# A change to a kernel

A Trainium2 kernel in Tile for eight cores. Each change is traced through the code before it is run; then its result is given, and at the end why.

## The inputs

From the reference program:

~~~python
kernel_name = 'mk_adaln_d1_jaxref_r4_f7cf9a'
~~~

The reference program's inputs, by name, type and shape, before any split over the cores:

~~~text
L0_attn_x: bfloat16 [4, 1024, 512]
L0_attn_ln1_g: bfloat16 [512]
L0_attn_ln1_b: bfloat16 [512]
L0_attn_ln2_g: bfloat16 [512]
L0_attn_ln2_b: bfloat16 [512]
L0_attn_tm_w: bfloat16 [512]
L0_attn_tm_u: bfloat16 [512]
L0_attn_tm_mu_r: bfloat16 [512]
L0_attn_tm_mu_k: bfloat16 [512]
L0_attn_tm_mu_v: bfloat16 [512]
L0_attn_tm_Wr: bfloat16 [512, 512]
L0_attn_tm_Wk: bfloat16 [512, 512]
L0_attn_tm_Wv: bfloat16 [512, 512]
L0_attn_tm_Wout: bfloat16 [512, 512]
L0_attn_cm_mu_r: bfloat16 [512]
L0_attn_cm_mu_k: bfloat16 [512]
L0_attn_cm_Wr: bfloat16 [512, 512]
L0_attn_cm_Wk: bfloat16 [512, 512]
L0_attn_cm_Wv: bfloat16 [512, 512]
L0_ffn_Wr: bfloat16 [8, 512]
L0_ffn_Wg: bfloat16 [8, 352, 512]
L0_ffn_Wu: bfloat16 [8, 352, 512]
L0_ffn_Wd: bfloat16 [8, 512, 352]
L0_ffn_Wsg: bfloat16 [704, 512]
L0_ffn_Wsu: bfloat16 [704, 512]
L0_ffn_Wsd: bfloat16 [512, 704]
L0_c: bfloat16 [4, 512]
L0_wmod: bfloat16 [512, 3072]
~~~

## The kernel

This version passes the check below. Parts that the changes do not touch are left out, as marked.

~~~python
import concourse.bass as bass
import concourse.tile as tile
from concourse import mybir
from concourse.libnrt import PhysicalAddress
from concourse.replica_groups import get_dma_mask_from_physical, logical_to_physical_core_id
BF = mybir.dt.bfloat16
F16 = mybir.dt.float16
F32 = mybir.dt.float32
I32 = mybir.dt.int32
U16 = mybir.dt.uint16
ALU = mybir.AluOpType
ACTF = mybir.ActivationFunctionType
AXX = mybir.AxisListType.X
ET = mybir.EngineType
AX = ("core_a", "core_b", "hbm")
AB = ("core_a", "core_b")
EPS = 1e-5
# ... lines 18 to 31 left out
def kernel(tc, ins, outs):
# ... lines 33 to 36 left out
    V, S, G, PE, SP = nc.vector, nc.scalar, nc.gpsimd, nc.tensor, nc.sync
    import contextlib
    es = contextlib.ExitStack()
    with es:
        pool = lambda n, b=1: es.enter_context(tc.sbuf_pool(name=n, bufs=b))
        cp, wp, ap_, kp = pool("const"), pool("wts"), pool("act"), pool("work", 2)
        ps = es.enter_context(tc.psum_pool(name="ps", bufs=3))
        pt_cm = tc.psum_pool(name="pt", bufs=1)
        pt = pt_cm.__enter__()
        ep_cm = tc.sbuf_pool(name="early", bufs=1)
# ... lines 47 to 53 stand in the diff
            S.dma_start(out=nat1[:, i, :], in_=A(TW[i])[:, :])
        wm = big(1)[:, 0:4096].rearrange("p (k n) -> p k n", k=4)
        wmod = ins["L0_wmod"][:, :].rearrange("(k p) n -> p k n", p=128)
        S.dma_start(out=wm[:, :, 512:1024], in_=wmod[:, :, 512:1024])
        S.dma_start(out=wm[:, :, 0:512], in_=wmod[:, :, 0:512])
        vrowA = kp.tile([6, 512], BF, tag="r2", name="vrowA")
        vrowB = kp.tile([12, 512], BF, tag="t2", name="vrowB")
        cown = kp.tile([1, 512], BF, tag="z", name="cown")
        xhr = kp.tile([2, 512], BF, tag="z", name="xhr")
        call = kp.tile([4, 512], BF, tag="t2", name="call")
        pid = nc.sync.partition_id()
        SP.dma_start(out=cown[:], in_=ins["L0_c"][bass.ds(pid // 2, 1), :])
        x_sb = ap_.tile([128, 4, 512], BF, name="x_sb")
        xin = A("x")
        for g in range(2):
            SP.dma_start(out=x_sb[:, 2 * g:2 * g + 2, :],
                         in_=xin[0, bass.ds((pid % 2) * 512 + g * 256, 256), :].rearrange("(t p) d -> p t d", p=128))
        SP.dma_start(out=xhr[:], in_=xin[0, bass.ds((pid % 2) * 510, 2), :])
        vecA = ("ln1_g", "ln1_b", "tm_mu_r", "tm_mu_k", "tm_mu_v", "tm_u")
        vecB = ("ln2_g", "ln2_b", "cm_mu_r", "cm_mu_k")
        for i, v in enumerate(vecA):
            SP.dma_start(out=vrowA[i:i + 1, :], in_=A(v)[:].unsqueeze(0))
        for i in range(3, 7):
            SP.dma_start(out=nat1[:, i, :], in_=A(TW[i])[:, :])
        ns = ap_.tile([128, 2052], BF, tag="xa", name="ns")
# ... lines 79 to 87 left out
        natd = ap_.tile([128, 2052], BF, tag="h2T", name="natd")[:, 0:1408].rearrange("p (a n) -> p a n", a=4)
# ... lines 89 to 92 left out
        G.memset(zerob[:], 0.0)
        ident = cp.tile([128, 128], BF, name="ident")
        G.memset(ident[:], 0.0)
        G.affine_select(out=ident[:], in_=ident[:], compare_op=ALU.not_equal, fill=1.0, base=0,
                        pattern=[[-1, 128]], channel_multiplier=1)
        pw = mm()
        warmup = lambda n: [PE.matmul(pw[:, 0:128], zerob[:], zerob[:], start=True, stop=True) for _ in range(n)]
        warmup(30)
        mhalf = cp.tile([128, 8], F32, name="mhalf")
        G.memset(mhalf[:], -0.5)
        onesm = cp.tile([128, 128], F32, name="onesm")
        G.memset(onesm[:], 1.0 / 512)
        mtab = cp.tile([128, 8, 5], F32, name="mtab")
        G.memset(mtab[:], 0.0)
        G.memset(mtab[:, 1:8:2, 0:1], 1.0)
        for b in range(4):
            G.memset(mtab[:, 2 * b:2 * b + 2, 1 + b:2 + b], 1.0)
        masks = cp.tile([128, 5], F32, name="masks")
        SP.dma_start(out=masks[:], in_=mtab[:].rearrange("p a b -> p (a b)")[:, bass.ds(pid * 5, 5)])
        maskc = masks[:, 0:1]
        for i, v in enumerate(vecB):
            SP.dma_start(out=vrowB[i:i + 1, :], in_=A(v)[:].unsqueeze(0))
        SP.dma_start(out=vrowB[4:12, :], in_=Fw("Wr")[:, :])
        onesb = cp.tile([128, 128], BF, name="onesb")
        G.memset(onesb[:], 1.0)
        tri = cp.tile([128, 128], BF, name="tri")
        G.memset(tri[:], 1.0)
        G.affine_select(out=tri[:], in_=tri[:], compare_op=ALU.is_gt, fill=0.0, base=0,
                        pattern=[[1, 128]], channel_multiplier=-1)
        io = lambda t, pat, **kw: G.iota(t, pat, allow_small_or_imprecise_dtypes=True, **kw)
        iota8 = cp.tile([128, 8], F32, name="iota8")
        io(iota8[:], [[1, 8]], base=0, channel_multiplier=0)
        base128 = cp.tile([128, 8], F32, name="base128")
        io(base128[:].rearrange("p (a b) -> p a b", a=4), [[256, 4], [R, 2]], base=0, channel_multiplier=0)
        it16 = cp.tile([128, 8, 16], BF, name="it16")
        io(it16[:], [[0, 8], [1, 16]], base=0, channel_multiplier=0)
        it64 = cp.tile([128, 64], BF, name="it64")
        io(it64[:], [[1, 64]], base=0, channel_multiplier=0)
        val4 = cp.tile([128, 2], F32, name="val4")
        io(val4[:], [[512, 2]], base=0, channel_multiplier=4)
# ... lines 133 to 146 stand in the diff
        src4 = ep.tile([128, 2848], BF, name="src4")
        src5 = ep.tile([128, 1536], BF, name="src5")
        dst1 = wp.tile([128, 8, 768], BF, name="dst1")
        dst2 = wp.tile([128, 8, 1024], BF, name="dst2")
        dst3 = wp.tile([128, 8, 1096], BF, name="dst3")
        dst4 = wp.tile([128, 8, 2848], BF, name="dst4")
        dst5 = wp.tile([128, 8, 1536], BF, name="dst5")
        def src_1():
            p = tp()
            for i in range(3):
                for j in range(2):
                    PE.transpose(p[:, (i * 2 + j) * 128:(i * 2 + j + 1) * 128], nat1[:, i, j * 128:(j + 1) * 128], ident[:])
            S.copy(src1[:].rearrange("p a b -> p (a b)"), p[:, 0:768])
        def src_2():
            p = tp()
            for i in range(4):
                for j in range(2):
                    PE.transpose(p[:, (i * 2 + j) * 128:(i * 2 + j + 1) * 128], nat1[:, 3 + i, j * 128:(j + 1) * 128], ident[:])
            S.copy(src2[:], p[:])
        def src_3():
            p = tp()
            for i in range(2):
                for a in range(4):
                    PE.transpose(p[:, i * 352 + a * 88:i * 352 + (a + 1) * 88], natg[0:88, i, a, :], ident[0:88, 0:88])
            S.copy(src3[:, 0:704], p[:, 0:704])
            p = tp()
            for f, (f0, fn) in enumerate(FT):
                PE.transpose(p[0:fn, f * 128:(f + 1) * 128], natsd[:, f0:f0 + fn], ident[:])
            S.copy(src3[:, 704:960], p[:, 0:256])
            S.copy(src3[0:96, 960:1088], p[0:96, 256:384])
            p = mm()
            for ct in range(2):
                for k in range(4):
                    PE.matmul(p[:, ct * 4:ct * 4 + 4], wms[:, k, ct * 128:(ct + 1) * 128], sc[:, k, 0:4], start=(k == 0), stop=(k == 3))
            S.copy(src3[:, 1088:1096], p[:, 0:8])
        def src_4():
            for i in range(2):
                for k2_ in range(2):
                    p = tp()
                    for kk in range(2):
                        k = k2_ * 2 + kk
                        for a in range(4):
                            PE.transpose(p[:, kk * 352 + a * 88:kk * 352 + (a + 1) * 88], natm[:, i, a, k * 128:(k + 1) * 128], ident[0:88, 0:88])
                    S.copy(src4[:, i * 1408 + k2_ * 704:i * 1408 + (k2_ + 1) * 704], p[:, 0:704])
        def src_5():
            for f, (f0, fn) in enumerate(FT):
                p = tp()
                for dt in range(4):
                    PE.transpose(p[0:fn, dt * 128:(dt + 1) * 128], natd[:, dt, f0:f0 + fn], ident[:])
                S.copy(src5[0:fn, f * 512:(f + 1) * 512], p[0:fn, 0:512])
        G.memset(src3[96:128, 960:1088], 0.0)
        G.memset(src4[:, 2816:2848], 0.0)
        G.memset(src5[96:128, 1024:1536], 0.0)
        warm = cp.tile([128, 1], F32, name="warm")
        S.activation(warm[:], mhalf[:, 0:1], ACTF.Sigmoid)
        src_1()
        ccol = cp.tile([128, 4, 5], F32, name="ccol")
        vcA = cp.tile([128, 4, 6], F32, name="vcA")
# ... lines 205 to 214 stand in the diff
                PE.transpose(pv[:, 4 * k:4 * k + 4], call[:, k * 128:(k + 1) * 128], ident[0:4, 0:4])
            V.tensor_copy(ccol[:, :, 0:4], pv[:, 0:16].rearrange("p (k v) -> p k v", k=4))
            S.activation(sg[:, :, 0:4], ccol[:, :, 0:4], ACTF.Sigmoid)
            V.tensor_mul(sc[:, :, 0:4], sg[:, :, 0:4], ccol[:, :, 0:4])
        def vecs_a():
            pv = tp()
            for k in range(4):
                PE.transpose(pv[:, k * 6:k * 6 + 6], vrowA[:, k * 128:(k + 1) * 128], ident[0:6, 0:6])
            V.tensor_copy(vcA[:], pv[:, 0:24].rearrange("p (k v) -> p k v", k=4))
            V.tensor_scalar(ub[:], vcA[:, :, 5], 18.420680743952367, None, ALU.add)
        def halo_cols():
            pv = tp()
            for k in range(4):
                PE.transpose(pv[:, k * 2:k * 2 + 2], xhr[:, k * 128:(k + 1) * 128], ident[0:2, 0:2])
            V.tensor_copy(xhc[:], pv[:, 0:8].rearrange("p (k v) -> p k v", k=4))
        def vecs_b():
            pv = tp()
            for k in range(4):
                PE.transpose(pv[:, k * 12:k * 12 + 12], vrowB[:, k * 128:(k + 1) * 128], ident[0:12, 0:12])
            V.tensor_copy(vcB[:], pv[:, 0:48].rearrange("p (k v) -> p k v", k=4)[:, :, 0:4])
            V.tensor_copy(wrT[:], pv[:, 0:48].rearrange("p (k v) -> p k v", k=4)[:, :, 4:12])
        def vc(name, k):
            if name in vecA:
                i = vecA.index(name)
                return vcA[:, k, i:i + 1]
            i = vecB.index(name)
            return vcB[:, k, i:i + 1]
        ub = cp.tile([128, 4], F32, name="ub")
        def lhs1(w, ct, dt):
            o = w * 256 + (ct % 2) * 128
            return dst1[:, dt * 2 + ct // 2, o:o + 128]
        def lhs2(w, ct, dt):
            o = w * 256 + (ct % 2) * 128
            return dst2[:, dt * 2 + ct // 2, o:o + 128]
        def row2(w, ct):
            o = w * 256 + (ct % 2) * 128
            return dst2[:, ct // 2:8:2, o:o + 128]
        r4 = lambda p: p[:].rearrange("p (a b) -> p a b", a=4)
        cc_cm = tc.collective(replica_groups=GROUPS, shared_outs=[dst1[:], dst2[:], dst3[:], dst4[:], dst5[:]], sems=10)
        cc1 = cc_cm.__enter__()
        def gather(i, d, s_):
            sap = s_[:].rearrange("p a b -> p (a b)") if len(s_.shape) == 3 else s_[:]
            inc = cc1.remote_dma_broadcast_einops(d[:], sap, remote_sem=cc1.sems[i], repeat="R p f -> S p R f",
                                                  local_sem=cc1.sems[5 + i])
            cc1.wait_inc(cc1.sems[5 + i], G.remote_dma_broadcast_local_sem_inc, acquire_for_writing=[s_[:]])
# ... lines 260 to 270 stand in the diff
                PE.matmul(p[:], scb[:, k, :], src[:, k, :], start=(k == 0), stop=(k == 3))
            return p
        def mod_cols():
            pv = tp()
            for i, t in enumerate((s_bc, a_bc)):
                for k in range(4):
                    PE.transpose(pv[:, (i * 4 + k) * 2:(i * 4 + k) * 2 + 1], t[0:1, k * 128:(k + 1) * 128], ident[0:1, 0:1])
# ... lines 278 to 320 stand in the diff
        h_sb = ap_.tile([128, 4, 512], BF, tag="h_sb", name="h_sb")
        hT = ap_.tile([128, 4, 514], BF, tag="hT", name="hT")
        xa = ap_.tile([128, 2052], BF, tag="xa", name="xa")[:, 0:2048].rearrange("p (t d) -> p t d", t=4)
# ... lines 324 to 417 stand in the diff
            mr = cp.tile([128, 8, 2, 4], F32, name="mr")
            V.tensor_mul(mr[:], dst3[:, :, 1088:1096].rearrange("p r (t b) -> p r t b", t=2),
                         masks[:, 1:5].unsqueeze(1).unsqueeze(1).to_broadcast([128, 8, 2, 4]))
            mv_ = cp.tile([128, 16], F32, name="mvl")
            V.reduce_sum(mv_[:], mr[:].rearrange("p r t b -> p (r t) b"), axis=AXX)
            V.tensor_copy(mcol[:, 8:12], mv_[:, 4:8])
            V.tensor_scalar(mcol[:, 12:16], mv_[:, 8:12], 1.0, None, ALU.add)
            gs = cp.tile([128, 16], F32, name="gs")
            V.tensor_scalar(gs[:], mv_[:], 0.0, 2.0, ALU.is_ge, ALU.mult)
            V.tensor_scalar(gs[:], gs[:], -1.0, None, ALU.add)
# ... lines 428 to 430 left out
            V.tensor_copy(mcol[:, 16:20], mv_[:, 12:16])
            for dst, o in ((ga, 0), (gb, 12)):
                p = mm()
                for k in range(4):
                    dg = kp.tile([128, 128], BF, tag="dA", name="dg", bufs=4)
                    V.tensor_scalar(dg[:], ident[:], mv_[:, o + k:o + k + 1], None, ALU.mult)
# ... lines 437 to 479 stand in the diff
            p = mm()
            for u in range(2):
                for k in range(4):
                    PE.matmul(p[:, u * 8:u * 8 + 8], hm[:, u * 128:(u + 1) * 128, k], wrT[:, k, :], start=(k == 0), stop=(k == 3))
            lg = t_([128, 2, 8], F32, "lg")
            V.tensor_copy(lg[:], p[:, 0:16].rearrange("p (u e) -> p u e", u=2))
# ... lines 486 to 493 left out
            for c in range(2):
                V.tensor_tensor(M[:, c], iota8[:].unsqueeze(1).to_broadcast([128, 2, 8]),
                                ixf[:, :, c:c + 1].to_broadcast([128, 2, 8]), ALU.is_equal)
            Ms = t_([128, 2, 8], BF, "Ms")
            V.tensor_add(Ms[:], M[:, 0], M[:, 1])
            p = mm()
# ... lines 500 to 512 left out
            V.tensor_scalar(ov[:], posn[:, 0:16], R - 0.5, 4096.0, ALU.is_ge, ALU.mult)
            V.tensor_add(ov[:], ov[:], posn[:, 0:16])
            pb = t_([128, 2, 8], F32, "pb")
            V.tensor_add(pb[:], ov[:].rearrange("p (u e) -> p u e", u=2), base128[:].unsqueeze(1).to_broadcast([128, 2, 8]))
# ... lines 517 to 523 left out
            V.tensor_scalar(si[:, 1], si[:, 0], 15, None, ALU.bitwise_and)
            V.tensor_scalar(si[:, 2], si[:, 0], 4, None, ALU.arith_shift_right)
            sf = t_([128, 2, 4], F32, "sf")
            V.tensor_copy(sf[:], si[:, 1:3])
            p = mm()
            for c in range(2):
                for u in range(2):
                    j = c * 2 + u
                    a = kp.tile([128, 128], BF, tag="dA", name="dA", bufs=4)
                    V.tensor_scalar(a[:], it16[:].rearrange("p a b -> p (a b)"), sf[:, 0, j:j + 1], None, ALU.is_equal)
                    b = kp.tile([128, 64], BF, tag="dB", name="dB", bufs=4)
                    V.tensor_scalar(b[:], it64[:], sf[:, 1, j:j + 1], val4[:, u:u + 1], ALU.is_equal, ALU.mult)
                    PE.matmul(p[:, 0:64], a[:], b[:], start=(j == 0), stop=(j == 3))
            s4 = t_([128, 4], F32, "s4")
            V.tensor_scalar(s4[:], sl[:], 1023.0, 2.0, ALU.min, ALU.mult)
            rb = t_([128, 4, 8], F16, "rb")
            V.tensor_mul(rb[:], s4[:].unsqueeze(2).to_broadcast([128, 4, 8]), R8[:].unsqueeze(1).to_broadcast([128, 4, 8]))
            PE.matmul(p[:, 64:96], Qm[:], rb[:].rearrange("p a b -> p (a b)"), start=True, stop=True)
# ... lines 542 to 544 left out
            V.tensor_sub(d[:], m8[:], m8[:, :, 0:1].to_broadcast([128, 2, 8]))
            e1 = t_([128, 2, 8], F32, "e1")
            e2 = t_([128, 2, 8], F32, "e2")
            S.activation(e1[:], d[:], ACTF.Sigmoid)
            S.activation(e2[:], d[:], ACTF.Sigmoid, scale=-1.0)
# ... lines 550 to 555 left out
            V.tensor_mul(w[:], e1[:, :, 0:2], sm2[:].unsqueeze(2).to_broadcast([128, 2, 2]))
            return dict(M=M, w=w, cnt=cnt, cnti=cnti, idx=idx)
        def overflow(rr, fp):
# ... lines 559 to 562 left out
            flag = nc.values_load(mosti[0:1, 0:1], engines=[ET.PE, ET.Activation, ET.DVE], min_val=0, max_val=256,
# ... lines 564 to 567 left out
        def dense(g, r, fp, base):
# ... lines 569 to 574 left out
                acc = [kp.tile([128, 512], F32, tag="dl", name="acc") for u in range(2)]
                for u in range(2):
                    V.memset(acc[u][:], 0.0)
                for e in range(8):
# ... lines 579 to 588 left out
                    for u in range(2):
# ... lines 590 to 592 left out
                        V.scalar_tensor_tensor(acc[u][:], p[:], wf[:, u, e:e + 1], acc[u][:], ALU.mult, ALU.add)
# ... lines 594 to 597 left out
        def shared(g):
            hm = hms[g]
            gu = late.tile([128, 2, 3, 256], BF, tag="sgu", name=f"sgu{g}")
            for hh in range(2):
                for f, (f0, fn) in enumerate(FT):
                    pp = mm()
                    for j in range(2):
                        for k in range(4):
                            PE.matmul(pp[0:fn, j * 256:(j + 1) * 256], dst3[:, k * 2 + hh, j * 352 + f0:j * 352 + f0 + fn], hm[:, :, k], start=(k == 0), stop=(k == 3))
                    sl = late.tile([128, 256], BF, tag="sl", name="sl", bufs=2)
                    S.activation(sl[0:fn, :], pp[0:fn, 0:256], ACTF.Silu)
                    V.tensor_mul(gu[0:fn, hh, f, :], sl[0:fn, :], pp[0:fn, 256:512])
            for u in range(2):
                tt = g * 2 + u
                p = mm()
                for hh in range(2):
                    for f, (f0, fn) in enumerate(FT):
                        PE.matmul(r4(p), gu[0:fn, hh, f, u * 128:(u + 1) * 128], dst3[0:fn, hh:8:2, 704 + f * 128:704 + (f + 1) * 128],
                                  start=(hh == 0 and f == 0), stop=(hh == 1 and f == 2))
                t = kp.tile([128, 512], BF, tag="t2", name="t2")
                V.tensor_mul(t[:], p[:], gb[:])
                V.tensor_add(bases[:, tt, :], t[:], x1[:, tt, :])
        def sparse(g, r, banks):
            hm = hms[g]
            yt = big(g)
            y = yt[:, 0:4096].rearrange("p (j a n i) -> p j i a n", j=2, a=4, i=2)
            G.tensor_scalar(yt[:, 0:4096].rearrange("p (a n i) -> p a (n i)", a=8, i=2)[:, :, 4 * R:512],
                            r["cnt"][:, 0:8].unsqueeze(2).to_broadcast([128, 8, 512 - 4 * R]), 0.0, None, ALU.mult)
            for e in range(8):
                if e % 2 == 0:
                    hgp = late.tile([128, 2 * R, 4], BF, tag="hg", name="hg", bufs=2)
                    G.indirect_copy(hgp[:], hm[:], r["idx"][:, e * 8:e * 8 + 16], i_know_this_is_slow=True)
                hg = hgp[:, (e % 2) * R:(e % 2) * R + R, :]
                ye = y[:, :, :, e // 2, (e % 2) * R:(e % 2) * R + R]
                n = nc.values_load(r["cnti"][0:1, e:e + 1], engines=[ET.PE], min_val=1, max_val=R,
# ... lines 633 to 642 left out
                sl = late.tile([128, 3 * R], BF, tag="esl", name="esl", bufs=2)
                S.activation(sl[:], pg[:, 0:3 * R], ACTF.Silu)
                gu = late.tile([128, 3, R], BF, tag="egu", name="egu", bufs=2)
# ... lines 646 to 651 left out
                if e % 2 == 0:
                    V.tensor_mul(ye, py[:, 0:4 * R].rearrange("p (j i n) -> p j i n", j=2, i=2),
                                 mcol[:, 16:20].rearrange("p (j i) -> p j i", j=2).unsqueeze(3).to_broadcast([128, 2, 2, R]))
                else:
                    for dt in range(4):
                        S.activation(ye[:, dt // 2, dt % 2, :], py[:, dt * R:(dt + 1) * R], ACTF.Identity, scale=mcol[:, 16 + dt:17 + dt])
            return yt
        def picks(g, r, yt):
            ys = []
            for j in range(2):
                t = late.tile([128, 512, 2], BF, tag=f"ysel{j}", name="ysel")
                G.indirect_copy(t[:], yt[:, j * 2048:(j + 1) * 2048].rearrange("p (n i) -> p n i", i=2), r["idx"][:, 64:96], i_know_this_is_slow=True)
                ys.append(t)
            return ys
        def combine(g, r, ys):
            for u in range(2):
                tt = g * 2 + u
                pp = []
                for c in range(2):
                    p = mm()
                    o = (c * 2 + u) * 128
                    for k in range(4):
                        PE.matmul(p[:, k * 128:(k + 1) * 128], ys[k // 2][:, o:o + 128, k % 2], ident[:], start=True, stop=True)
                    pp.append(p)
                t = kp.tile([128, 512], F32, tag="dl", name="cmb")
# ... lines 677 to 716 stand in the diff
        pb = es.enter_context(tc.psum_pool(name="pb", bufs=1))
        banks = [pb.tile([128, 512], F32, name=f"bank{i}") for i in range(5)]
        for b in banks:
            PE.matmul(b[:], zerob[:], x_sb[:, 0, :], start=True, stop=True)
        of = out[:, :, :].rearrange("b t d -> (b t) d").rearrange("(r t p) d -> r t p d", r=8, t=4)
        shared(0)
# ... lines 723 to 726 left out
        with tc.collective(replica_groups=GROUPS, shared_outs=[land[:, :, :, :]], sems=4) as cc:
            def send(g):
                for arm in tc.SwitchCoreId([ET.Pool, ET.SP]):
                    rank = arm.logical % 8
                    dst = logical_to_physical_core_id(arm.logical - rank, arm.node_id_4)
                    pa = PhysicalAddress.from_phys(dst, node_id=arm.node_id_4)
                    if rank == 0:
                        if g == 0:
                            cc.wait_entry_barrier(synchronizes=[land[:, :, :, :]])
                        due = sum(get_dma_mask_from_physical(logical_to_physical_core_id(arm.logical + i, arm.node_id_4), dst).bit_count()
                                  for i in range(1, 8))
                        for tt in (2 * g, 2 * g + 1):
                            cc.wait_inc(cc.sems[tt], due, acquire=[land[:, tt, :, :]])
                            SP.dma_start(out=of[0, tt], in_=outT[tt])
                            SP.dma_start(out=of[1:8, tt], in_=land[1:8, tt, :, :])
                    else:
                        mask = get_dma_mask_from_physical(arm.pa.phys, dst)
                        for tt in (2 * g, 2 * g + 1):
                            cc.remote_dma(land[rank, tt, :, :], outT[tt], remote_sem=cc.sems[tt],
                                          pid=pa.pnc, routing_id=pa.rid, dma_engine_mask=mask)
# ... lines 747 to 753 left out
~~~

## The check

Each version is built for the chip and then run in the instruction-level simulator with its race detector on. The run must end, and the outputs must be finite and agree with the reference within bounds. A version can fail by a data race, a semaphore race, a deadlock, NaN or inf, wrong values, a read of memory that it has not written, or a refusal by the build. The simulator fills memory that was never written with NaN and refuses most reads of bytes that still belong to an earlier tile. Tile gives a tile its slot at its first write; tiles of one tag take their slots in the order in which the code first writes them, while other ready work may be reordered; a deadlock over slots is found when the kernel is built.

## Change 1, to the kernel above

~~~diff
--- before.py
+++ after.py
@@ -47,7 +47,10 @@
         ep = ep_cm.__enter__()
         mm = lambda: ps.tile([128, 512], F32, tag="mm", name="mm")
         ma = lambda: pt.tile([128, 512], F32, tag="ma", name="ma", bufs=2)
-        tp = lambda: pt.tile([128, 1024], BF, tag="tp", name="tp", bufs=3)
+        mb = lambda: pt.tile([128, 512], F32, tag="mb", name="mb", bufs=1)
+        tp = lambda: pt.tile([128, 1024], BF, tag="tp", name="tp", bufs=2)
+        man = contextlib.ExitStack()
+        man.enter_context(tc.manual_schedule(engines={ET.PE, ET.Activation, ET.DVE, ET.Pool}))
         big = lambda i: ap_.tile([128, 4112], BF, tag=f"big{i}", name=f"big{i}")
         nat1 = ep.tile([128, 7, 256], BF, name="nat1")
         for i in range(3):
@@ -133,14 +136,15 @@
         pidx = cp.tile([128, 1], I32, name="pidx")
         io(pidx[:], [[0, 1]], base=0, channel_multiplier=1)
         plo = cp.tile([128, 2], I32, name="plo")
-        V.tensor_scalar(plo[:, 0:1], pidx[:], 15, None, ALU.bitwise_and)
-        V.tensor_scalar(plo[:, 1:2], pidx[:], 4, None, ALU.arith_shift_right)
         plof = cp.tile([128, 2], F32, name="plof")
-        V.tensor_copy(plof[:], plo[:])
         Qm = cp.tile([128, 128], F16, name="Qm")
-        V.tensor_scalar(Qm[:], it16[:].rearrange("p a b -> p (a b)"), plof[:, 0:1], None, ALU.is_equal)
         R8 = cp.tile([128, 8], F32, name="R8")
-        V.tensor_scalar(R8[:], iota8[:], plof[:, 1:2], None, ALU.is_equal)
+        def consts_v():
+            V.tensor_scalar(plo[:, 0:1], pidx[:], 15, None, ALU.bitwise_and)
+            V.tensor_scalar(plo[:, 1:2], pidx[:], 4, None, ALU.arith_shift_right)
+            V.tensor_copy(plof[:], plo[:])
+            V.tensor_scalar(Qm[:], it16[:].rearrange("p a b -> p (a b)"), plof[:, 0:1], None, ALU.is_equal)
+            V.tensor_scalar(R8[:], iota8[:], plof[:, 1:2], None, ALU.is_equal)
         src1 = ep.tile([128, 3, 256], BF, name="src1")
         src2 = ep.tile([128, 1024], BF, name="src2")
         src3 = ep.tile([128, 1096], BF, name="src3")
@@ -205,10 +209,14 @@
         xhc = cp.tile([128, 4, 2], F32, name="xhc")
         vcB = cp.tile([128, 4, 4], F32, name="vcB")
         wrT = cp.tile([128, 4, 8], BF, name="wrT")
-        pv = tp()
-        for k in range(4):
-            PE.transpose(pv[:, 2 * k:2 * k + 1], cown[:, k * 128:(k + 1) * 128], ident[0:1, 0:1])
-        V.tensor_copy(ccol[:, :, 4], pv[:, 0:8:2])
+        def c_own():
+            pv = tp()
+            for k in range(4):
+                PE.transpose(pv[:, 2 * k:2 * k + 1], cown[:, k * 128:(k + 1) * 128], ident[0:1, 0:1])
+            V.tensor_copy(ccol[:, :, 4], pv[:, 0:8:2])
+            S.activation(sg[:, :, 4], ccol[:, :, 4], ACTF.Sigmoid)
+            V.tensor_mul(sc[:, :, 4], sg[:, :, 4], ccol[:, :, 4])
+            V.tensor_copy(scb[:], sc[:, :, 4:5].to_broadcast([128, 4, 128]))
         def c_all():
             pv = tp()
             for k in range(4):
@@ -260,11 +268,8 @@
             cc1.wait_inc(cc1.sems[i], inc, acquire=[d[:]])
         gather(0, dst1, src1)
         sg = cp.tile([128, 4, 5], F32, name="sg")
-        S.activation(sg[:, :, 4], ccol[:, :, 4], ACTF.Sigmoid)
         sc = cp.tile([128, 4, 5], BF, name="sc")
-        V.tensor_mul(sc[:, :, 4], sg[:, :, 4], ccol[:, :, 4])
         scb = cp.tile([128, 4, 128], BF, name="scb")
-        V.tensor_copy(scb[:], sc[:, :, 4:5].to_broadcast([128, 4, 128]))
         def mod_row(src):
             p = mm()
             for k in range(4):
@@ -278,43 +283,55 @@
             V.tensor_copy(mcol[:, 0:8], pv[:, 0:16:2])
         s_bc = ep.tile([128, 512], BF, name="s_bc")
         a_bc = ep.tile([128, 512], BF, name="a_bc")
-        def stats2(srcs, halo=None, n=0):
-            mv = kp.tile([128, 4, 2], F32, tag="mv", bufs=4, name="mv")
-            hmean = None
-            if halo is not None:
+        def newstat():
+            mv = kp.tile([128, 2, 2], F32, tag="mv", bufs=4, name="mv")
+            rs = kp.tile([128, 2], F32, tag="rs", bufs=4, name="rs")
+            return mv, rs
+        def bn(st_, u, src):
+            st = kp.tile([128, 6], F32, tag="st", bufs=6, name="st")
+            V.bn_stats(st[:], src)
+            V.bn_aggr(st_[0][:, u, :], st[:])
+        def powr(dst, src, n):
+            G.tensor_scalar(dst, src, EPS, None, ALU.add)
+            G.tensor_tensor(dst, dst, mhalf[:, 0:n], ALU.pow)
+        def rstd(st_):
+            powr(st_[1][:], st_[0][:, :, 1], 2)
+        def apply(st_, u, dst, src, eng):
+            mv, rs = st_
+            if eng == "S":
+                nm = kp.tile([128, 1], F32, tag="nm", bufs=4, name="nm")
+                V.scalar_tensor_tensor(nm[:], mv[:, u, 0:1], -1.0, rs[:, u:u + 1], ALU.mult, ALU.mult)
+                S.activation(dst, src, ACTF.Identity, bias=nm[:], scale=rs[:, u:u + 1])
+            else:
+                V.tensor_scalar(dst, src, mv[:, u, 0:1], rs[:, u:u + 1], ALU.subtract, ALU.mult)
+        class Halo:
+            def __init__(self, src, n):
+                self.src, self.n = src, n
+            def sums(self):
+                n = self.n
                 e = kp.tile([128, 4, 4], F32, tag="he", name="he")
-                V.tensor_copy(e[:, :, 0:n], halo)
+                V.tensor_copy(e[:, :, 0:n], self.src)
                 V.tensor_mul(e[:, :, n:2 * n], e[:, :, 0:n], e[:, :, 0:n])
-                p = mm()
+                self.p = mm()
                 for k in range(4):
-                    PE.matmul(p[:, 0:2 * n], onesm[:], e[:, k, 0:2 * n], start=(k == 0), stop=(k == 3))
-            for u in range(2):
-                st = kp.tile([128, 6], F32, tag="st", bufs=6, name="st")
-                V.bn_stats(st[:], srcs[u])
-                V.bn_aggr(mv[:, u, :], st[:])
-                if u == 0 and halo is not None:
-                    hmean = kp.tile([128, 4], F32, tag="hm_", name="hm_")
-                    V.tensor_copy(hmean[:, 0:2 * n], p[:, 0:2 * n])
-                    q = kp.tile([128, 2], F32, tag="hq", name="hq")
-                    V.tensor_mul(q[:, 0:n], hmean[:, 0:n], hmean[:, 0:n])
-                    V.tensor_sub(mv[:, 2:2 + n, 1], hmean[:, n:2 * n], q[:, 0:n])
-            rs = kp.tile([128, 4], F32, tag="rs", bufs=4, name="rs")
-            G.tensor_scalar(rs[:, 0:2 + n], mv[:, 0:2 + n, 1], EPS, None, ALU.add)
-            G.tensor_tensor(rs[:, 0:2 + n], rs[:, 0:2 + n], mhalf[:, 0:2 + n], ALU.pow)
-            return mv, rs, hmean
-        def apply2(dsts, srcs, mr_):
-            mv, rs = mr_[0:2]
-            nm = kp.tile([128, 1], F32, tag="nm", bufs=4, name="nm")
-            V.scalar_tensor_tensor(nm[:], mv[:, 1, 0:1], -1.0, rs[:, 1:2], ALU.mult, ALU.mult)
-            S.activation(dsts[1], srcs[1], ACTF.Identity, bias=nm[:], scale=rs[:, 1:2])
-            V.tensor_scalar(dsts[0], srcs[0], mv[:, 0, 0:1], rs[:, 0:1], ALU.subtract, ALU.mult)
-        def apply_halo(dst, src, n, mr_, sc_, of_):
-            rs, m = mr_[1:3]
-            z = kp.tile([128, 4, 2], F32, tag="hz", name="hz")
-            V.tensor_sub(z[:, :, 0:n], src, m[:, 0:n].unsqueeze(1).to_broadcast([128, 4, n]))
-            V.tensor_mul(z[:, :, 0:n], z[:, :, 0:n], rs[:, 2:2 + n].unsqueeze(1).to_broadcast([128, 4, n]))
-            V.tensor_mul(z[:, :, 0:n], z[:, :, 0:n], sc_.to_broadcast([128, 4, n]))
-            V.tensor_add(dst, z[:, :, 0:n], of_.to_broadcast([128, 4, n]))
+                    PE.matmul(self.p[:, 0:2 * n], onesm[:], e[:, k, 0:2 * n], start=(k == 0), stop=(k == 3))
+            def stat(self):
+                n = self.n
+                self.m = kp.tile([128, 4], F32, tag="hm_", name="hm_")
+                V.tensor_copy(self.m[:, 0:2 * n], self.p[:, 0:2 * n])
+                q = kp.tile([128, 2], F32, tag="hq", name="hq")
+                V.tensor_mul(q[:, 0:n], self.m[:, 0:n], self.m[:, 0:n])
+                V.tensor_sub(q[:, 0:n], self.m[:, n:2 * n], q[:, 0:n])
+                powr(q[:, 0:n], q[:, 0:n], n)
+                self.q = q
+                z = kp.tile([128, 4, 2], F32, tag="hz", name="hz")
+                V.tensor_sub(z[:, :, 0:n], self.src, self.m[:, 0:n].unsqueeze(1).to_broadcast([128, 4, n]))
+                self.z = z
+            def out(self, dst, sc_, of_):
+                n, z = self.n, self.z
+                V.tensor_mul(z[:, :, 0:n], z[:, :, 0:n], self.q[:, 0:n].unsqueeze(1).to_broadcast([128, 4, n]))
+                V.tensor_mul(z[:, :, 0:n], z[:, :, 0:n], sc_.to_broadcast([128, 4, n]))
+                V.tensor_add(dst, z[:, :, 0:n], of_.to_broadcast([128, 4, n]))
         def transposed(pz, z, u):
             for k in range(4):
                 PE.transpose(pz[:, k * 256 + u * 128:k * 256 + (u + 1) * 128], z[:, k * 128:(k + 1) * 128], ident[:])
@@ -324,94 +341,59 @@
         h2T = ap_.tile([128, 2052], BF, tag="h2T", name="h2T")[:].rearrange("p (k n) -> p k n", k=4)
         hraw = cp.tile([128, 4, 2], F32, name="hraw")
         zt2 = lambda: kp.tile([128, 2, 512], BF, tag="z", name="z", bufs=2)
-        def ln0(g):
-            z = h_sb[:, 2 * g:2 * g + 2, :]
-            srcs = [x_sb[:, g * 2 + u, :] for u in range(2)]
-            st = stats2(srcs, *((xhc[:], 2) if g == 0 else ()))
-            apply2([z[:, u, :] for u in range(2)], srcs, st)
-            return z, st
         zt = cp.tile([128, 4, 2], F32, name="zt")
-        def s1a(g, zs):
-            z, st0 = zs
-            pz = tp()
-            if g == 0:
-                apply_halo(hraw[:], xhc[:], 2, st0, mcol[:, 4:8].unsqueeze(2), mcol[:, 0:4].unsqueeze(2))
-            V.tensor_mul(z, z, a_bc[:].unsqueeze(1).to_broadcast([128, 2, 512]))
-            V.tensor_add(z, z, s_bc[:].unsqueeze(1).to_broadcast([128, 2, 512]))
-            z1 = zt2()
-            srcs = [h_sb[:, g * 2 + u, :] for u in range(2)]
-            st = stats2(srcs, *((hraw[:], 2) if g == 0 else ()))
-            apply2([z1[:, u, :] for u in range(2)], srcs, st)
-            if g == 0:
-                apply_halo(zt[:], hraw[:], 2, st, vcA[:, :, 0:1], vcA[:, :, 1:2])
-                V.tensor_scalar(hT[:, :, 0:2], zt[:], maskc, None, ALU.mult)
-            for u in range(2):
-                transposed(pz, z1[:, u], u)
+        xah = cp.tile([128, 4, 1], F32, name="xah")
+        zh = cp.tile([128, 4, 1], F32, name="zh")
+        hz_ = lambda g: h_sb[:, 2 * g:2 * g + 2, :]
+        def evac(dst, pz, sc_, of_):
             for k in range(4):
-                S.activation(hT[:, k, 2 + g * 256:258 + g * 256], pz[:, k * 256:(k + 1) * 256],
-                             ACTF.Identity, bias=vc("ln1_b", k), scale=vc("ln1_g", k))
+                S.activation(dst(k), pz[:, k * 256:(k + 1) * 256], ACTF.Identity, bias=of_(k), scale=sc_(k))
         def mixes(dsts, srcT, mus, lo, n, soff, ways):
             dl = kp.tile([128, 4, 258], BF, tag="dl", name="dl")
             cur = [srcT[:, k, lo + soff:lo + soff + n] for k in range(4)]
             prv = [srcT[:, k, lo + soff - 1:lo + soff - 1 + n] for k in range(4)]
-            for k in range(4):
-                V.tensor_sub(dl[:, k, 0:n], cur[k], prv[k])
-            for d, mu, way in zip(dsts, mus, ways):
-                for k in range(4):
-                    if way == "S":
-                        S.activation(d[:, k, lo:lo + n], dl[:, k, 0:n], ACTF.Identity, scale=vc(mu, k))
-            for d, mu, way in zip(dsts, mus, ways):
-                for k in range(4):
-                    if way == "S":
-                        V.tensor_add(d[:, k, lo:lo + n], d[:, k, lo:lo + n], prv[k])
-                    else:
-                        V.scalar_tensor_tensor(d[:, k, lo:lo + n], dl[:, k, 0:n], vc(mu, k), prv[k], ALU.mult, ALU.add)
-        def s1b(g):
+            def one(i, k):
+                d, mu, way = dsts[i], mus[i], ways[i]
+                if i == 0:
+                    V.tensor_sub(dl[:, k, 0:n], cur[k], prv[k])
+                if way == "S":
+                    S.activation(d[:, k, lo:lo + n], dl[:, k, 0:n], ACTF.Identity, scale=vc(mu, k))
+                    V.tensor_add(d[:, k, lo:lo + n], d[:, k, lo:lo + n], prv[k])
+                else:
+                    V.scalar_tensor_tensor(d[:, k, lo:lo + n], dl[:, k, 0:n], vc(mu, k), prv[k], ALU.mult, ALU.add)
+            return [[(lambda i=i, k=k: one(i, k)) for k in range(4)] for i in range(len(dsts))]
+        def run(l):
+            for f in l:
+                f()
+        def rkv(g, dt):
             lo, n = (0, 257) if g == 0 else (257, 256)
-            mixes((xk, xr, xv), hT, ("tm_mu_k", "tm_mu_r", "tm_mu_v"), lo, n, 1, "VSS")
-            for dt in range(4):
-                pr, pk, pv_ = mm(), mm(), ma()
-                for w, p, src in ((1, pk, xk), (0, pr, xr), (2, pv_, xv)):
-                    for ct in range(4):
-                        PE.matmul(p[:, 0:n], lhs1(w, ct, dt), src[:, ct, lo:lo + n], start=(ct == 0), stop=(ct == 3))
-                ks_ = kp.tile([128, 257], BF, tag="sk", name="sk")
-                S.activation(ks_[:, 0:n], pk[:, 0:n], ACTF.Sigmoid, bias=ub[:, dt:dt + 1])
-                rs_ = kp.tile([128, 257], BF, tag="sr", name="sr")
-                S.activation(rs_[:, 0:n], pr[:, 0:n], ACTF.Sigmoid)
-                vs_ = kp.tile([128, 257], BF, tag="sv", name="sv")
-                V.tensor_mul(vs_[:, 0:n], pv_[:, 0:n], ks_[:, 0:n])
-                V.tensor_mul(rw[:, dt, lo:lo + n], vs_[:, 0:n], rs_[:, 0:n])
-            if g == 0:
-                p = mm()
-                for dt in range(4):
-                    for ct in range(4):
-                        PE.matmul(p[:, dt:dt + 1], lhs2(0, ct, dt), rw[:, ct, 0:1], start=(ct == 0), stop=(ct == 3))
-                xah = cp.tile([128, 4, 1], F32, name="xah")
-                V.tensor_add(xah[:, :, 0], hraw[:, :, 1], p[:, 0:4])
-            pz = tp()
+            pr, pk, pv_ = mm(), mm(), mb()
+            for w, p, src in ((1, pk, xk), (0, pr, xr), (2, pv_, xv)):
+                for ct in range(4):
+                    PE.matmul(p[:, 0:n], lhs1(w, ct, dt), src[:, ct, lo:lo + n], start=(ct == 0), stop=(ct == 3))
+            ks_ = kp.tile([128, 257], BF, tag="sk", name="sk")
+            S.activation(ks_[:, 0:n], pk[:, 0:n], ACTF.Sigmoid, bias=ub[:, dt:dt + 1])
+            rs_ = kp.tile([128, 257], BF, tag="sr", name="sr")
+            S.activation(rs_[:, 0:n], pr[:, 0:n], ACTF.Sigmoid)
+            vs_ = kp.tile([128, 257], BF, tag="sv", name="sv")
+            V.tensor_mul(vs_[:, 0:n], pv_[:, 0:n], ks_[:, 0:n])
+            V.tensor_mul(rw[:, dt, lo:lo + n], vs_[:, 0:n], rs_[:, 0:n])
+        def wout(g):
             pp = []
             for u in range(2):
                 tt = g * 2 + u
                 p = ma()
+                PE.matmul(p[:], ident[:], h_sb[:, tt, :], start=True, stop=False)
                 for ct in range(4):
-                    PE.matmul(r4(p), rw[:, ct, 1 + tt * 128:129 + tt * 128], row2(0, ct), start=(ct == 0), stop=False)
-                PE.matmul(p[:], ident[:], h_sb[:, tt, :], start=False, stop=True)
+                    PE.matmul(r4(p), rw[:, ct, 1 + tt * 128:129 + tt * 128], row2(0, ct), start=False, stop=(ct == 3))
                 pp.append(p)
-            z1 = zt2()
-            srcs = [p[:] for p in pp]
-            st = stats2(srcs, *((xah[:], 1) if g == 0 else ()))
-            apply2([z1[:, u, :] for u in range(2)], srcs, st)
-            if g == 0:
-                zh = cp.tile([128, 4, 1], F32, name="zh")
-                apply_halo(zh[:], xah[:], 1, st, vcB[:, :, 0:1], vcB[:, :, 1:2])
-                V.tensor_scalar(h2T[:, :, 0:1], zh[:], maskc, None, ALU.mult)
-            for u in range(2):
-                S.copy(xa[:, g * 2 + u, :], pp[u][:])
-            for u in range(2):
-                transposed(pz, z1[:, u], u)
-            for k in range(4):
-                S.activation(h2T[:, k, 1 + g * 256:257 + g * 256], pz[:, k * 256:(k + 1) * 256],
-                             ACTF.Identity, bias=vc("ln2_b", k), scale=vc("ln2_g", k))
+            return pp
+        def wout_halo():
+            p = mm()
+            for dt in range(4):
+                for ct in range(4):
+                    PE.matmul(p[:, dt:dt + 1], lhs2(0, ct, dt), rw[:, ct, 0:1], start=(ct == 0), stop=(ct == 3))
+            V.tensor_add(xah[:, :, 0], hraw[:, :, 1], p[:, 0:4])
         ga = cp.tile([128, 512], BF, name="ga")
         gb = cp.tile([128, 512], BF, name="gb")
         def late_mod():
@@ -437,43 +419,33 @@
                     PE.matmul(p[:, k * 128:(k + 1) * 128], onesb[:], dg[:], start=True, stop=True)
                 S.copy(dst[:], p[:])
         k2 = ap_.tile([128, 4, 514], BF, tag="hT", name="k2")
-        def s2(g):
-            lo = g * 256
+        def s2_base(g):
             for tt in (2 * g, 2 * g + 1):
                 G.tensor_tensor(xa[:, tt, :], xa[:, tt, :], ga[:], ALU.mult)
                 G.tensor_tensor(xa[:, tt, :], xa[:, tt, :], x_sb[:, tt, :], ALU.add)
-            mixes((xk, xr), h2T, ("cm_mu_k", "cm_mu_r"), lo, 256, 1, "VS")
-            for dt in range(4):
-                p = mm()
-                for ct in range(4):
-                    PE.matmul(p[:, 0:256], lhs2(2, ct, dt), xk[:, ct, lo:lo + 256], start=(ct == 0), stop=(ct == 3))
-                rk = kp.tile([128, 256], BF, tag="rk", name="rk")
-                S.activation(rk[:], p[:, 0:256], ACTF.Relu)
-                V.tensor_mul(k2[:, dt, lo:lo + 256], rk[:], rk[:])
-            pz = tp()
-            for u in range(2):
-                tt = g * 2 + u
-                tk = slice(tt * 128, (tt + 1) * 128)
-                p = ma()
-                for ct in range(4):
-                    PE.matmul(r4(p), xr[:, ct, tk], row2(1, ct), start=(ct == 0), stop=(ct == 3))
-                r2 = kp.tile([128, 512], BF, tag="r2", name="r2")
-                S.activation(r2[:], p[:], ACTF.Sigmoid)
-                p = mm()
-                for ct in range(4):
-                    PE.matmul(r4(p), k2[:, ct, tk], row2(3, ct), start=(ct == 0), stop=(ct == 3))
-                V.tensor_mul(r2[:], r2[:], ga[:])
-                t = kp.tile([128, 512], BF, tag="t2", name="t2")
-                V.tensor_mul(t[:], p[:], r2[:])
-                V.tensor_add(x1[:, tt, :], t[:], xa[:, tt, :])
-            z1 = zt2()
-            srcs = [x1[:, g * 2 + u, :] for u in range(2)]
-            apply2([z1[:, u, :] for u in range(2)], srcs, stats2(srcs))
-            for u in range(2):
-                transposed(pz, z1[:, u], u)
-            for k in range(4):
-                S.activation(hms[g][:, :, k], pz[:, k * 256:(k + 1) * 256],
-                             ACTF.Identity, bias=mcol[:, 8 + k:9 + k], scale=mcol[:, 12 + k:13 + k])
+        def s2_k(g, dt):
+            lo = g * 256
+            p = mm()
+            for ct in range(4):
+                PE.matmul(p[:, 0:256], lhs2(2, ct, dt), xk[:, ct, lo:lo + 256], start=(ct == 0), stop=(ct == 3))
+            rk = kp.tile([128, 256], BF, tag="rk", name="rk")
+            S.activation(rk[:], p[:, 0:256], ACTF.Relu)
+            V.tensor_mul(k2[:, dt, lo:lo + 256], rk[:], rk[:])
+        def s2_r(tt):
+            p = ma()
+            for ct in range(4):
+                PE.matmul(r4(p), xr[:, ct, tt * 128:(tt + 1) * 128], row2(1, ct), start=(ct == 0), stop=(ct == 3))
+            r2 = kp.tile([128, 512], BF, tag="r2", name="r2")
+            S.activation(r2[:], p[:], ACTF.Sigmoid)
+            V.tensor_mul(r2[:], r2[:], ga[:])
+            return r2
+        def s2_v(tt, r2):
+            p = mm()
+            for ct in range(4):
+                PE.matmul(r4(p), k2[:, ct, tt * 128:(tt + 1) * 128], row2(3, ct), start=(ct == 0), stop=(ct == 3))
+            t = kp.tile([128, 512], BF, tag="t2", name="t2")
+            V.tensor_mul(t[:], p[:], r2[:])
+            V.tensor_add(x1[:, tt, :], t[:], xa[:, tt, :])
         def router(g):
             hm = hms[g]
             t_ = lambda shape, dt_, name: ap_.tile(shape, dt_, name=f"{name}{g}")
@@ -677,40 +649,182 @@
                 V.scalar_tensor_tensor(t[:], pp[0][:], r["w"][:, u, 0:1], bases[:, tt, :], ALU.mult, ALU.add)
                 V.scalar_tensor_tensor(outT[tt], pp[1][:], r["w"][:, u, 1:2], t[:], ALU.mult, ALU.add)
         mcol = cp.tile([128, 20], F32, name="mcol")
+        xrk = big(0)[:].rearrange("p (a k n) -> p a k n", a=2, k=4)
+        xr, xk = xrk[:, 0], xrk[:, 1]
+        xsrc = lambda g: [x_sb[:, g * 2 + u, :] for u in range(2)]
+        hsrc = lambda g: [h_sb[:, g * 2 + u, :] for u in range(2)]
+        c_own()
+        st0 = [newstat() for g in range(2)]
+        for u in range(2):
+            bn(st0[0], u, xsrc(0)[u])
+        rstd(st0[0])
+        pa = mod_row(wm[:, :, 512:1024])
+        for u in range(2):
+            bn(st0[1], u, xsrc(1)[u])
+        rstd(st0[1])
+        S.activation(a_bc[:], pa[:], ACTF.Identity, bias=1.0)
+        for g in range(2):
+            for u in range(2):
+                apply(st0[g], 1 - u, hsrc(g)[1 - u], xsrc(g)[1 - u], "SV"[u])
         halo_cols()
-        zz = [ln0(g) for g in range(2)]
-        S.activation(a_bc[:], mod_row(wm[:, :, 512:1024])[:], ACTF.Identity, bias=1.0)
-        S.copy(s_bc[:], mod_row(wm[:, :, 0:512])[:])
+        H0 = Halo(xhc[:], 2)
+        H0.sums()
+        psr = mod_row(wm[:, :, 0:512])
+        S.copy(s_bc[:], psr[:])
+        for g in range(2):
+            V.tensor_mul(hz_(g), hz_(g), a_bc[:].unsqueeze(1).to_broadcast([128, 2, 512]))
+        H0.stat()
         mod_cols()
+        V.tensor_add(hz_(0), hz_(0), s_bc[:].unsqueeze(1).to_broadcast([128, 2, 512]))
+        st1 = [newstat() for g in range(2)]
+        for u in range(2):
+            bn(st1[0], u, hsrc(0)[u])
+        rstd(st1[0])
+        H0.out(hraw[:], mcol[:, 4:8].unsqueeze(2), mcol[:, 0:4].unsqueeze(2))
+        H1 = Halo(hraw[:], 2)
+        H1.sums()
+        V.tensor_add(hz_(1), hz_(1), s_bc[:].unsqueeze(1).to_broadcast([128, 2, 512]))
+        bn(st1[1], 0, hsrc(1)[0])
+        z10 = zt2()
+        apply(st1[0], 1, z10[:, 1], hsrc(0)[1], "S")
+        apply(st1[0], 0, z10[:, 0], hsrc(0)[0], "V")
+        bn(st1[1], 1, hsrc(1)[1])
+        H1.stat()
+        rstd(st1[1])
         vecs_a()
-        s1a(0, zz[0])
+        pz0 = tp()
+        for u in range(2):
+            transposed(pz0, z10[:, u], u)
+        g1_ = lambda k: vc("ln1_g", k)
+        b1_ = lambda k: vc("ln1_b", k)
+        evac(lambda k: hT[:, k, 2:258], pz0, g1_, b1_)
+        H1.out(zt[:], vcA[:, :, 0:1], vcA[:, :, 1:2])
+        V.tensor_scalar(hT[:, :, 0:2], zt[:], maskc, None, ALU.mult)
         src_2()
         gather(1, dst2, src2)
-        s1a(1, zz[1])
+        z11 = zt2()
+        apply(st1[1], 0, z11[:, 0], hsrc(1)[0], "V")
+        apply(st1[1], 1, z11[:, 1], hsrc(1)[1], "V")
+        xvr = big(1)[:].rearrange("p (a k n) -> p a k n", a=2, k=4)
+        xv, rw = xvr[:, 0], xvr[:, 1]
+        M3 = ("tm_mu_k", "tm_mu_r", "tm_mu_v")
+        m0 = mixes((xk, xr, xv), hT, M3, 0, 257, 1, "VVS")
+        run(m0[0])
+        pz1 = tp()
+        for u in range(2):
+            transposed(pz1, z11[:, u], u)
+        run(m0[1])
+        evac(lambda k: hT[:, k, 258:514], pz1, g1_, b1_)
+        run(m0[2])
+        m1 = mixes((xk, xr, xv), hT, M3, 257, 256, 1, "VSS")
+        rkv(0, 0)
+        run(m1[0][0:2])
+        rkv(0, 1)
+        run(m1[0][2:4])
+        rkv(0, 2)
         c_all()
         src_3()
         gather(2, dst3, src3)
-        xrk = big(0)[:].rearrange("p (a k n) -> p a k n", a=2, k=4)
-        xvr = big(1)[:].rearrange("p (a k n) -> p a k n", a=2, k=4)
-        xr, xk, xv, rw = xrk[:, 0], xrk[:, 1], xvr[:, 0], xvr[:, 1]
+        run(m1[1])
+        rkv(0, 3)
+        run(m1[2])
+        rkv(1, 0)
+        vecs_b()
         src_4()
         gather(3, dst4, src4)
+        wout_halo()
+        H2 = Halo(xah[:], 1)
+        H2.sums()
+        pp0 = wout(0)
+        rkv(1, 1)
+        st2 = [newstat() for g in range(2)]
+        for u in range(2):
+            bn(st2[0], u, pp0[u][:])
+        H2.stat()
+        rstd(st2[0])
+        rkv(1, 2)
+        z20 = zt2()
+        apply(st2[0], 1, z20[:, 1], pp0[1][:], "S")
+        apply(st2[0], 0, z20[:, 0], pp0[0][:], "V")
+        for u in range(2):
+            S.copy(xa[:, u, :], pp0[u][:])
+        H2.out(zh[:], vcB[:, :, 0:1], vcB[:, :, 1:2])
+        V.tensor_scalar(h2T[:, :, 0:1], zh[:], maskc, None, ALU.mult)
+        pz0 = tp()
+        for u in range(2):
+            transposed(pz0, z20[:, u], u)
+        g2_ = lambda k: vc("ln2_g", k)
+        b2_ = lambda k: vc("ln2_b", k)
+        evac(lambda k: h2T[:, k, 1:257], pz0, g2_, b2_)
+        rkv(1, 3)
+        N2 = ("cm_mu_k", "cm_mu_r")
+        n0 = mixes((xk, xr), h2T, N2, 0, 256, 1, "VS")
+        run(n0[0])
+        pp1 = wout(1)
         src_5()
         gather(4, dst5, src5)
-        vecs_b()
-        s1b(0)
-        s1b(1)
+        for u in range(2):
+            bn(st2[1], u, pp1[u][:])
+        rstd(st2[1])
+        run(n0[1])
+        z21 = zt2()
+        apply(st2[1], 1, z21[:, 1], pp1[1][:], "S")
+        apply(st2[1], 0, z21[:, 0], pp1[0][:], "V")
+        for u in range(2):
+            S.copy(xa[:, 2 + u, :], pp1[u][:])
+        for dt in range(4):
+            s2_k(0, dt)
         ep_cm.__exit__(None, None, None)
         late = es.enter_context(tc.sbuf_pool(name="late", bufs=1))
+        pz1 = tp()
+        for u in range(2):
+            transposed(pz1, z21[:, u], u)
+        evac(lambda k: h2T[:, k, 257:513], pz1, g2_, b2_)
         late_mod()
         x1 = late.tile([128, 4, 512], BF, name="x1")
         hms = [late.tile([128, 256, 4], BF, name=f"hm{g}") for g in range(2)]
         land = nc.dram_tensor("land", [8, 4, 128, 512], BF)
         bases = ap_.tile([128, 4, 512], BF, tag="h_sb", name="bases")
-        s2(0)
+        s2_base(0)
+        r20 = [s2_r(tt) for tt in (0, 1)]
+        n1 = mixes((xk, xr), h2T, N2, 256, 256, 1, "VS")
+        run(n1[0])
+        for tt in (0, 1):
+            s2_v(tt, r20[tt])
+        st3 = [newstat() for g in range(2)]
+        for u in range(2):
+            bn(st3[0], u, x1[:, u, :])
+        rstd(st3[0])
+        s2_base(1)
+        run(n1[1])
+        for dt in range(4):
+            s2_k(1, dt)
+        z30 = zt2()
+        apply(st3[0], 1, z30[:, 1], x1[:, 1, :], "S")
+        apply(st3[0], 0, z30[:, 0], x1[:, 0, :], "V")
+        pz0 = tp()
+        for u in range(2):
+            transposed(pz0, z30[:, u], u)
+        c3 = lambda k: mcol[:, 12 + k:13 + k]
+        b3 = lambda k: mcol[:, 8 + k:9 + k]
+        evac(lambda k: hms[0][:, :, k], pz0, c3, b3)
+        r21 = [s2_r(tt) for tt in (2, 3)]
+        for tt in (2, 3):
+            s2_v(tt, r21[tt - 2])
+        for u in range(2):
+            bn(st3[1], u, x1[:, 2 + u, :])
+        rstd(st3[1])
+        consts_v()
         r0 = router(0)
-        s2(1)
+        z31 = zt2()
+        apply(st3[1], 1, z31[:, 1], x1[:, 3, :], "S")
+        apply(st3[1], 0, z31[:, 0], x1[:, 2, :], "V")
+        pz1 = tp()
+        for u in range(2):
+            transposed(pz1, z31[:, u], u)
+        evac(lambda k: hms[1][:, :, k], pz1, c3, b3)
         r1 = router(1)
+        man.close()
         outA = ap_.tile([128, 2052], BF, tag="xa", name="outA")
         outT = [outA[:, t * 512:(t + 1) * 512] for t in range(4)]
         pt_cm.__exit__(None, None, None)
~~~

### Trace

1. The diff, hunk by hunk.
   - PSUM pool `pt` gains tag `mb` (1 buffer), `tp` drops from 3 to 2, and `tc.manual_schedule` is entered for PE, Activation, DVE and Pool.
   - The V constants for `Qm`, `R8` move into `consts_v`.
   - The own-c column work moves into `c_own`, taking the `sg`, `sc`, `scb` writes with it.
   - `stats2`, `apply2`, `apply_halo` become `newstat`, `bn`, `powr`, `rstd`, `apply`, `Halo` (tags `mv`, `rs`, `st`, `nm`, `he`, `hm_`, `hq`, `hz`).
   - `ln0`, `s1a`, `s1b` become `evac`, `mixes` with closures, `rkv`, `wout`, `wout_halo`; `xah` and `zh` are declared early.
   - `s2` splits into `s2_base`, `s2_k`, `s2_r`, `s2_v`.
   - The main sequence is rewritten as one interleaved order; `big(0)`/`big(1)` are rebound at new places; `man.close()` follows `router(1)`.

2. PSUM banks. `mm` takes 3 and `pt` takes 2 (`ma`) + 1 (`mb`) + 2 (`tp`) = 5, so 8 of 8; before it was 3 + 2 + 3. The skill page on PSUM gives 8 banks of 2 KiB, and each tile is 2 KiB. This fits.

3. Names used in closures. `c_own` reads `sg`, `sc`, `scb`; they are created after `gather(0, ...)` and `c_own()` is called later, next to `xsrc`. `mcol` is made before `mod_cols()`. `consts_v()` precedes `router(0)`, the first user of `Qm`, `R8`. `x1` and `hms` exist before `s2_v`. Every name is bound by its call.

4. Statistics. `bn` writes `st_[0][:, u, :]` in a `[128, 2, 2]` tile; `rstd` reads `[:, :, 1]` with two columns and `mhalf[:, 0:2]`. GpSimd touches only SBUF tiles here, so its lack of a PSUM port is respected. `mv` has 4 slots: st0 takes two, st1 two, and st2[0] reuses one whose last reader (`apply(st0[0], ...)`) is far behind. No conflict.

5. Halo. `H0.sums` fills `e[:, :, 0:4]` with n = 2, the matmul reads the same columns, `stat` copies `p[:, 0:4]` and forms variance in `q`, then `powr`. For `H2`, n = 1 and columns 0:2 are used. `H2.p` stays live across `rkv(1, 1)`, which takes two `mm`: 1 + 2 = 3 slots, enough.

6. `mb` and `ma` in order. `rkv(0, 1)` writes `mb` only after `V.tensor_mul(vs_...)` of `rkv(0, 0)`, which stands ahead on DVE. `pp0` holds both `ma` until `S.copy(xa[:, u, :], pp0[u][:])`; `pp1` comes after that. In `wout` the identity matmul now starts the group over the whole bank and the other four add, with `stop=(ct == 3)`. The sum is the same.

7. Tag `z`: `cown`, `xhr`, `z10`, `z11`, `z20`, `z21`, `z30`, `z31` over 2 slots. `z10` follows `c_own`, `z11` follows `halo_cols`, and `z20` follows the transposes of `z10`. `z21` follows those of `z11`. Each release lies earlier in the code than the claim. Tags `r2` and `t2` behave alike: `vecs_a`, `vecs_b`, `c_all` precede `s2_r` and `s2_v`.

8. Single-buffer tags in `ap_` (`pool("act")`, bufs 1). `k2` shares tag `hT` with `hT`; its first write is in `s2_k(0, 0)`, after `run(m1[2])`, the last reader. `bases` shares `h_sb`; it is written in `shared(0)`, after `wout(1)`. `xa` shares with `ns`; its first write follows `src_3` and `src_4`, though what is cut from `ns` stands in lines left out.

9. Tag `h2T` has two tiles: `natd = ap_.tile([128, 2052], BF, tag="h2T", name="natd")` and `h2T = ap_.tile([128, 2052], BF, tag="h2T", name="h2T")`. One slot serves both. The readers of `natd` are in `src_5`: `PE.transpose(p[0:fn, ...], natd[:, dt, f0:f0 + fn], ident[:])`. Is `src_5()` still ahead of the first write of `h2T`? Formerly `src_5()` stood before `s1b(0)`. Now the order is `V.tensor_scalar(h2T[:, :, 0:1], zh[:], maskc, ...)`, `transposed(pz0, z20...)`, `evac(lambda k: h2T[:, k, 1:257], ...)`, `rkv(1, 3)`, `run(n0[0])`, `pp1 = wout(1)`, then `src_5()`. The claim precedes the old tile's last readers.

10. Can PE run ahead to `src_5` while DVE waits at that write? Under the manual schedule the four engines keep code order. PE passes the `pz0` transposes and the matmuls of `rkv(1, 3)`: their `mm` and `mb` slots are freed by ACT and DVE work of `rkv(1, 2)`, which stands before the blocked write. Next is `wout(1)`, which reads `rw[:, ct, 257:385]` for all four `ct`. `rw[:, 3, 257:513]` is written by `V.tensor_mul(rw[:, dt, lo:lo + n], ...)` of `rkv(1, 3)`, on DVE after the blocked `V.tensor_scalar(h2T...)`. ACT is stopped as well, since `evac` writes the same tile.

11. The ring is closed: DVE's write of `h2T` waits for the release of `natd`; that waits for the transposes in `src_5` on PE; PE stands at `wout(1)` ahead of them; and `wout(1)` waits for DVE's `rw`. No DMA or semaphore value can break it, as the release depends on every reader of `natd`.

12. `big(0)` now gets its first `xk` write in `run(m0[0])`, before `src_3` and `src_4`. Whether `natg` or `natm` lies in `big(0)` is in lines left out, so this remains open; if so, it would be a ring of the same kind, met earlier. `big(1)` held `wm`, last read by `psr = mod_row(...)`, before `xv` and `rw` are written.

13. Weighing. Sums, shapes and most tags close. The `h2T`/`natd` ring rests on printed lines and on the in-order schedule, and holds for any timing. Since slots are settled at build, the forecast is that the build reports a deadlock over slots before any value is computed.

Verdict before the run: it deadlocks (chance of passing: 4 in 100).

### Result

The version deadlocked.

~~~text
concourse.bass_interp.DeadlockException: Deadlock detected!
Tile h2T_278 (needed by I-829, InstTensorScalarPtr from kernel.py::752) is waiting for a slot of tag 'h2T' (without tag= or offset=, a tile's tag is its name) of pool 'act' (bufs=1); all of that tag's slots are held by natd_154.
If the tiles on a line above must be live at the same time, raise bufs= for their tag or give some of them another tag.
Core 0, ins I-840, InstActivation from kernel.py::350 deadlocked waiting for instruction I-839, InstActivation from kernel.py::350 to start in instruction I-840
Core 0, ins I-841, InstActivation from kernel.py::350 deadlocked waiting for instruction I-840, InstActivation from kernel.py::350 to start in instruction I-841
Core 0, ins I-859, InstActivation from kernel.py::375 deadlocked waiting for instruction I-842, InstActivation from kernel.py::350 to start in instruction I-859
Core 0, ins I-861, InstActivation from kernel.py::377 deadlocked waiting for instruction I-859, InstActivation from kernel.py::375 to start in instruction I-861
Core 0, ins I-863, InstTensorTensor from kernel.py::379 deadlocked waiting for instruction I-859, InstActivation from kernel.py::375 to complete in instruction I-863
Core 0, ins I-863, InstTensorTensor from kernel.py::379 deadlocked waiting for instruction I-829
~~~

## Trying a fix

Steps 9 to 11 found it: h2T_278 is the new tile, natd_154 the holder, I-829 the halo write, I-839 to I-842 the blocked `evac`, I-859 to I-863 `rkv(1, 3)`. The repair tried here places `src_5()` before the first write of `h2T`.

~~~diff
--- before.py
+++ after.py
@@ -749,4 +749,6 @@
         for u in range(2):
             S.copy(xa[:, u, :], pp0[u][:])
+        src_5()
+        gather(4, dst5, src5)
         H2.out(zh[:], vcB[:, :, 0:1], vcB[:, :, 1:2])
         V.tensor_scalar(h2T[:, :, 0:1], zh[:], maskc, None, ALU.mult)
@@ -762,6 +764,4 @@
         run(n0[0])
         pp1 = wout(1)
-        src_5()
-        gather(4, dst5, src5)
         for u in range(2):
             bn(st2[1], u, pp1[u][:])
~~~

The last printed readers of `natd` now precede the claim, and the ACT copies that free their two `tp` slots follow only work already ordered ahead. The blocked I-829 stood after the claims of `big(0)` and `xa`, so step 12's doubt seems settled. Printed slot orders after it also close. The risk left is in `router`'s unprinted lines, or a race or refusal that the deadlock hid. Chance of passing: 77 in 100.

The patched version passed the check.

The run confirms the order repair: the check passed, though the patched version was not run on a chip. The patch cures the fault. It gives up only the late place of `src_5()` and `gather(4, dst5, src5)`, behind `rkv(1, 3)`, `run(n0[0])` and `wout(1)`; the rest of the interleave stays. After `gather(3, dst4, src4)`, where the pair stood before the change, is another place, not run here.

## Why change 1 failed

The rule is that a tile claims its slot at its first write, and the slot comes free only after the last use of the tile that holds it. The first half comes from the statement of the check; the message shows the second at work in pool `act`, built with one buffer. Before the change `src_5()` stood ahead of `s1b(0)`, so `natd` was finished before `h2T` was written.

On a chip. The build stops while the instructions are being ordered, so no program exists and nothing reaches a chip.

The trace in hindsight. Steps 9 to 11 decided it and hold: one slot for two tiles, the claim ahead of `src_5`, and `wout(1)` holding the tensor engine in between.

Step 12 left open, on left-out lines, whether `natg` or `natm` lies in `big(0)`. The patched version still writes `xk` in `run(m0[0])` before `src_3` and `src_4`, and it passes, so no such ring exists there. Step 8 likewise rested on left-out lines for what is cut from `ns`; the pass settles that order too. The in-order behaviour of the manual schedule was inferred. The message bears it out for ACT (I-840 waits for I-839 to start) and for DVE (I-863 waits for I-829); its printed lines name no instruction of the tensor engine, so that link rests on the code order.

To carry over. When a reordering is put under a manual schedule, list each tag that has more tiles than buffers and check that no use of the tile whose slot is to be taken depends, by any route (data, the order on its engine, another tag's slot), on the first write of the new one.
